# A change to a kernel

A Trainium2 kernel in raw Bass. Each change is traced through the code before it is run; then its result is given, and at the end why.

## The inputs

From the reference program:

~~~python
kernel_name = 'mk_adj_preln_d2_adj_r2_b6f35d'
~~~

The reference program's inputs, by name, type and shape:

~~~text
x: float32 [16, 512, 384]
adj: bool [16, 512, 512]
L0_gnn_W: float32 [12, 384, 32]
L0_gnn_b: float32 [32]
L0_gnn_w_src: float32 [12, 32, 1]
L0_gnn_w_dst: float32 [12, 32, 1]
L0_gnn_H_w: float32 [384, 384]
L0_gnn_H_b: float32 [384]
L1_gnn_Wq: float32 [384, 384]
L1_gnn_bq: float32 [384]
L1_gnn_Wk: float32 [384, 384]
L1_gnn_bk: float32 [384]
L1_gnn_Wv: float32 [384, 384]
L1_gnn_bv: float32 [384]
L1_gnn_Wf: float32 [384, 384]
L1_gnn_bf: float32 [384]
~~~

## The kernel

This version passes the check below. Parts that the changes do not touch are left out, as marked.

~~~python
from contextlib import ExitStack
import concourse.bass as bass
from concourse import mybir
F32, F32R, BF16, U8 = mybir.dt.float32, mybir.dt.float32r, mybir.dt.bfloat16, mybir.dt.uint8
ALU = mybir.AluOpType
ACT = mybir.ActivationFunctionType
AX_X = mybir.AxisListType.X
P = 128
NBATCH, N, D = 16, 512, 384
NT = N // P
KT = D // P
GH, GE = 12, 32
PAIRS = GH // 2
AH, AE = 6, 64
APAIRS = AH // 2
EPS = 1e-5
SLOPE = 0.2
# ... lines 18 to 21 left out
        self.parity = c % 2
# ... lines 23 to 29 left out
        self.sem, self.per_batch = sem, per_batch
        self.credit = 2 * per_batch
    def done(self, batch, n):
        return batch.j * (2 * self.per_batch) + ((batch.c + 2) * self.per_batch + n)
# ... lines 34 to 37 left out
    def sem(self, batch):
        return self.sems[batch.parity]
    def done(self, batch):
        return batch.half() * (16 * self.count) + 32 * self.count
# ... lines 42 to 52 left out
def graph_phase(nc, x, adj, w, b, w_src, w_dst, h_w, h_b, x1):
    with ExitStack() as ctx:
        def sb(name, shape, dt=F32):
            return ctx.enter_context(nc.sbuf_tensor("g_" + name, shape, dt))
        def sem(name):
            return ctx.enter_context(nc.semaphore("g_" + name))
        def steps(name, per_batch):
            return Steps(sem(name), per_batch)
        ident = sb("ident", [P, P])
        identb = sb("identb", [P, P], BF16)
        w_hi, w_lo = sb("w_hi", [P, KT, D], F32R), sb("w_lo", [P, KT, D], F32R)
        hw_hi, hw_lo = sb("hw_hi", [P, KT, D], F32R), sb("hw_lo", [P, KT, D], F32R)
        wsd = sb("wsd", [P, KT, P])
        select = sb("select", [P, GH, P], F32R)
        ones_r = sb("ones_r", [P, P], F32R)
        hb_rows = sb("hb_rows", [P, D], F32R)
        hb32 = sb("hb32", [P, D])
        bias1 = sb("bias1", [P, D])
        minus_half = sb("minus_half", [P, NT])
        xin = [sb(f"xin{i}", [P, NT, D]) for i in range(2)]
        xh = [sb(f"xh{i}", [P, NT, D]) for i in range(2)]
        adj8 = [sb(f"adj8_{i}", [P, NT, N], U8) for i in range(2)]
        adjb = sb("adjb", [P, NT, N], BF16)
        adjT = [sb(f"adjT{i}", [P, NT, N], BF16) for i in range(2)]
        deg = sb("deg", [P, NT])
        lone = [sb(f"lone{i}", [P, NT]) for i in range(2)]
        stats = sb("stats", [P, NT, 6])
# ... lines 80 to 86 stand in the diff
        th = sb("th", [P, NT, D])
        hs = sb("hs", [P, NT, D])
        gate = [sb(f"gate{i}", [P, NT, D]) for i in range(2)]
        thT = sb("thT", [P, KT, N])
        ext = sb("ext", [P, 8])
        s_clip = sb("s_clip", [P, N])
        g_row = sb("g_row", [P, N])
        g_rows = [sb(f"g_rows{i}", [P, N], F32R) for i in range(2)]
        qb_rows = sb("qb_rows", [P, N])
        qb = [sb(f"qb{i}", [P, NT, 44]) for i in range(2)]
        h2 = [sb(f"h2_{i}", [P, NT, GH, GE + 1]) for i in range(2)]
        hmean = [sb(f"hmean{i}", [P, D]) for i in range(2)]
# ... lines 99 to 106 left out
        feat = [sb(f"feat{i}", [P, NT, D]) for i in range(2)]
        ex = sb("ex", [P, NT, D])
# ... lines 109 to 111 left out
        ps_f = [ctx.enter_context(nc.psum_tensor(f"g_ps_f{i}", [P, 512], F32)) for i in range(3)]
        weights_in, consts_in = sem("weights_in"), sem("consts_in")
# ... lines 114 to 120 stand in the diff
        adj_cast = steps("adj_cast", NT)
        stat_done = steps("stat_done", NT)
        mv_done = steps("mv_done", NT)
        var_eps = steps("var_eps", 1)
        rstd_done = steps("rstd_done", 1)
        shift_done = steps("shift_done", 1)
        h0_done = steps("h0_done", NT)
        xh_done = steps("xh_done", 1)
        hT_ready = steps("hT_ready", KT)
        hi_done = steps("hi_done", KT)
        lo_done = steps("lo_done", KT)
        adjT_ready = steps("adjT_ready", NT)
        adjT_done = steps("adjT_done", NT)
# ... lines 134 to 136 left out
        h_ready = steps("h_ready", NT)
        th_done = steps("th_done", NT)
        hs_done = steps("hs_done", NT)
        z_ready = steps("z_ready", NT)
# ... lines 141 to 146 stand in the diff
        ext_done = steps("ext_done", 7)
        clip_done = steps("clip_done", 1)
        qbrow_done = steps("qbrow_done", 2)
        grow_done = steps("grow_done", 1)
        ghi_done = steps("ghi_done", 1)
        glo_done = steps("glo_done", 1)
        qbT_ready = steps("qbT_ready", 1)
        qb_done = steps("qb_done", 1)
        h2_done = steps("h2_done", 2)
        g_ready = steps("g_ready", GH)
        g_done = steps("g_done", GH)
        prob_done = steps("prob_done", GH * NT)
        prob_used = steps("prob_used", GH * NT)
        oT_done = steps("oT_done", PAIRS)
        out_ready = steps("out_ready", PAIRS)
        dn_done = steps("dn_done", PAIRS)
# ... lines 163 to 179 stand in the diff
        place = {use[0]: n for n, use in enumerate(front_uses)}
        def bank(name, i=0):
            return ps_f[place[(name, i)] % 3]
        def wait_bank(pe, batch, name, i=0):
            n = place[(name, i)] - 3
            for done, count in front_uses[n % len(front_uses)][1:]:
                pe.wait_ge(done.sem, done.done(batch, count if n >= 0 else count - done.per_batch))
# ... lines 187 to 189 left out
        def _(sp):
# ... lines 191 to 195 left out
            def load(batch):
                p = batch.parity
                sp.wait_ge(adj_cast.sem, adj_cast.done(batch, -NT))
                sp.sem_inc(alone_sp, 1)
                sp.dma_start(adj8[p][:, :, :], adj[batch.index, :, :].rearrange("(t p) m -> p t m", p=P)
                             ).then_inc(adj_in.sem(batch), 16)
                sp.wait_ge(h0_done.sem, h0_done.done(batch, -NT))
                sp.sem_inc(alone_sp, 1)
                sp.wait_ge(xh_done.sem, xh_done.done(batch, -1))
                sp.sem_inc(alone_sp, 1)
# ... lines 206 to 212 stand in the diff
            def slot(att, front, tail):
                if front is not None:
                    load(front)
                if tail is not None:
                    store(tail)
            run_slots(sp, slot)
            for c in (NBATCH - 2, NBATCH - 1):
                sp.wait_ge(x1_out.sem(Batch(0, c)), x1_out.done(Batch(0, c)))
# ... lines 221 to 227 stand in the diff
            pool.memset(wsd[:, :, :], 0.0).then_inc(const_made, 1)
            pool.memset(hb32[:, :], 0.0).then_inc(const_made, 1)
            pool.wait_ge(const_made, 4)
            pool.affine_select(out=ident[:, :], in_=ident[:, :], compare_op=ALU.not_equal, fill=1.0,
                               base=0, pattern=[[-1, P]], channel_multiplier=1).then_inc(const_made, 1)
            pool.affine_select(out=self32[:, :, :], in_=self32[:, :, :], compare_op=ALU.not_equal, fill=1.0,
                               base=0, pattern=[[-1, GH], [0, P]], channel_multiplier=1).then_inc(const_made, 1)
# ... lines 235 to 239 left out
            for r in range(4):
                for src, at in ((w_src, 0), (w_dst, 32), (w_dst, 64)):
                    cols = flat[GE * r:GE * (r + 1), r + at:r + at + 2 * (P + 4) + 1:P + 4]
                    pool.dma_start(cols, src.rearrange("(q r) e o -> r e (q o)", r=4)[r, :, :],
                                   allow_slow_non_contiguous=True).then_inc(consts_in, 16)
            pool.dma_start(hb32[0:1, :], h_b.rearrange("(o n) -> o n", o=1)).then_inc(consts_in, 16)
            pool.dma_start(hb32[32:33, :], h_b.rearrange("(o n) -> o n", o=1)).then_inc(consts_in, 16)
            pool.dma_start(bias1[:, :].rearrange("p (a e) -> p a e", a=GH),
# ... lines 248 to 270 stand in the diff
            act.activation(hw_hi[:, :, :], stage[:, 1], ACT.Identity).then_inc(const_hi, 1)
            act.wait_ge(const_made, 8)
            act.activation(select[:, :, :], self32[:, :, :], ACT.Identity).then_inc(const_hi, 1)
            act.activation(identb[:, :], ident[:, :], ACT.Identity).then_inc(const_hi, 1)
            def front_cast(f):
                p = f.parity
                act.wait_ge(adj_in.sem(f), adj_in.done(f))
                act.wait_ge(adjT_ready.sem, adjT_ready.done(f, 0))
                act.wait_ge(lone_done.sem, lone_done.done(f, 0))
                for t in range(NT):
# ... lines 281 to 294 stand in the diff
                act.wait_ge(cshi_done.sem, cshi_done.done(f, 0))
                for k in range(KT):
# ... lines 297 to 330 stand in the diff
                act.wait_ge(ext_done.sem, ext_done.done(f, 7))
                act.wait_ge(qbT_ready.sem, qbT_ready.done(f, 0))
                act.activation(qb_rows[32:32 + GH, :], rows[32:32 + GH, :], ACT.Exp,
                               bias=ext[32:32 + GH, 2:3], scale=SLOPE - 1.0).then_inc(qbrow_done.sem, 1)
                act.activation(qb_rows[64:64 + GH, :], rows[64:64 + GH, :], ACT.Exp,
                               bias=ext[64:64 + GH, 3:4]).then_inc(qbrow_done.sem, 1)
                act.wait_ge(clip_done.sem, clip_done.done(f, 1))
                act.wait_ge(glo_done.sem, glo_done.done(f, 0))
# ... lines 339 to 345 stand in the diff
                act.activation(g_all[:, h % 4], ps_g[h % 2][:, :], ACT.Copy).then_inc(g_done.sem, 1)
            def slot(att, f, tail):
                if att is not None:
                    spread(att, 0)
                    spread(att, 1)
                for pr in range(PAIRS):
# ... lines 352 to 371 stand in the diff
            for s in (hT_ready, adjT_ready, h_ready, z_ready, hm_ready, thT_ready, rows_ready, qbT_ready,
                      g_ready, prob_used, out_ready):
                pe.sem_inc(s.sem, s.credit)
# ... lines 375 to 378 left out
            def split_product(out, pairs, bias=None):
                terms = []
                for a_hi, a_lo, b_hi, b_lo in pairs:
                    terms += [(a_hi, b_hi), (a_hi, b_lo), (a_lo, b_hi)]
                if bias is not None:
                    terms.append(bias)
                for n, (lhs, rhs) in enumerate(terms):
                    mm = pe.matmul(out, lhs, rhs, start=n == 0, stop=n == len(terms) - 1)
                return mm
            def front_transpose(f):
                for k in range(KT):
                    wait_bank(pe, f, "hT", k)
# ... lines 391 to 398 stand in the diff
                    pe.wait_ge(adj_cast.sem, adj_cast.done(f, NT))
                    for t in range(NT):
# ... lines 401 to 418 stand in the diff
                split_product(bank("hm")[:, 0:D], [(cs_hi[:, k], cs_lo[:, k], w_hi[:, k], w_lo[:, k])
                                                   for k in range(KT)]).then_inc(hm_ready.sem, 1)
            def front_thT(f):
                for k in range(KT):
                    wait_bank(pe, f, "thT", k)
                    for t in range(NT):
                        pe.wait_ge(th_done.sem, th_done.done(f, t + 1))
                        mm = pe.transpose(bank("thT", k)[:, t * P:(t + 1) * P], th[:, t, k * P:(k + 1) * P],
                                          ident[:, :])
                    mm.then_inc(thT_ready.sem, 1)
            def front_rows(f):
                wait_bank(pe, f, "rows")
                pe.wait_ge(thT_done.sem, thT_done.done(f, KT))
                for k in range(KT):
                    mm = pe.matmul(bank("rows")[:, :], wsd[:, k], thT[:, k], start=k == 0, stop=k == KT - 1)
                mm.then_inc(rows_ready.sem, 1)
            def front_qbT(f):
                wait_bank(pe, f, "qbT")
                pe.wait_ge(qbrow_done.sem, qbrow_done.done(f, 2))
                for t in range(NT):
# ... lines 439 to 445 stand in the diff
                    pe.wait_ge(glo_done.sem, glo_done.done(b, 1))
                pe.wait_ge(g_done.sem, g_done.done(b, h - 1))
                pe.matmul(ps_g[h % 2][:, :], select[:, h], g_rows[b.parity][:, :], start=True, stop=True
                          ).then_inc(g_ready.sem, 1)
            def turn(b, pr):
                pe.wait_ge(oT_done.sem, oT_done.done(b, pr + 1))
                pe.wait_ge(feat_done.sem, feat_done.done(b, pr))
                for t in range(NT):
                    mm = pe.transpose(ps_t[:, t], oT[pr % 2][:, t * P:(t + 1) * P], ident[:, :])
                mm.then_inc(out_ready.sem, 1)
            def slot(att, f, tail):
# ... lines 457 to 459 left out
                for pr in range(PAIRS):
                    if att is not None:
# ... lines 462 to 464 left out
                        if pr == 0:
                            pe.wait_ge(h2_done.sem, h2_done.done(att, 2))
                        pe.wait_ge(oT_done.sem, oT_done.done(att, pr - 1))
                        for m in range(NT):
                            for a in range(2):
                                h = 2 * pr + a
                                n = 8 * pr + 2 * m + a
                                pe.wait_ge(prob_done.sem, prob_done.done(att, n + 1))
# ... lines 473 to 488 stand in the diff
            dve.memset(g_rows[1][:, :].bitcast(F32), 0.0).then_inc(const_lo, 1)
            dve.memset(ps_o[0][:, :], 0.0).then_inc(const_lo, 1)
            dve.memset(ps_o[1][:, :], 0.0).then_inc(const_lo, 1)
            dve.memset(ones_r[:, :].bitcast(F32), 1.0).then_inc(const_lo, 1)
            dve.wait_ge(const_hi, 4)
            dve.tensor_tensor(w_lo[:, :, :], stage[:, 0], w_hi[:, :, :], ALU.subtract).then_inc(const_lo, 1)
            dve.tensor_tensor(hw_lo[:, :, :], stage[:, 1], hw_hi[:, :, :], ALU.subtract).then_inc(const_lo, 1)
# ... lines 496 to 503 left out
            def front_norm(f):
                p = f.parity
                dve.wait_ge(x_in.sem(f), x_in.done(f))
                for t in range(NT):
                    dve.bn_stats(stats[:, t], xin[p][:, t]).then_inc(stat_done.sem, 1)
                dve.wait_ge(rstd_done.sem, rstd_done.done(f, 0))
                dve.wait_ge(shift_done.sem, shift_done.done(f, 0))
                for t in range(NT):
                    dve.wait_ge(stat_done.sem, stat_done.done(f, t + 1))
                    dve.sem_inc(alone_dve, 1)
# ... lines 514 to 519 stand in the diff
                                         op0=ALU.mult, op1=ALU.mult).then_inc(shift_done.sem, 1)
            def front_transposed(f):
                dve.wait_ge(z_ready.sem, z_ready.done(f, 0))
                for k in range(KT):
# ... lines 524 to 529 stand in the diff
                                  ).then_inc(lone_done.sem, 1)
                dve.wait_ge(cshi_done.sem, cshi_done.done(f, 1))
                dve.scalar_tensor_tensor(out=cs_lo[:, :, :],
                                         in0=colsum[:, :].unsqueeze(2).broadcast_to([P, KT, P]),
                                         scalar=1.0 / N, in1=cs_hi[:, :, :], op0=ALU.mult, op1=ALU.subtract
                                         ).then_inc(cslo_done.sem, 1)
            def front_rows(f):
                rows = bank("rows")
# ... lines 538 to 554 left out
                dve.tensor_scalar(s_clip[0:GH, :], rows[0:GH, :], ext[0:GH, 4:5], ext[0:GH, 5:6],
                                  ALU.max, ALU.min).then_inc(clip_done.sem, 1)
            def front_split_g(f):
                p = f.parity
                dve.wait_ge(grow_done.sem, grow_done.done(f, 1))
                dve.wait_ge(g_ready.sem, g_ready.done(f, -GH))
                dve.tensor_copy(g_rows[p][0:GH, :], g_row[0:GH, :]).then_inc(ghi_done.sem, 1)
# ... lines 562 to 589 stand in the diff
                        dve.wait_ge(prob_used.sem, prob_used.done(b, n - 7))
                        dve.scalar_tensor_tensor(out=prob[:, n % 8], in0=g_all[:, h % 4],
                                                 scalar=qb[p][:, m, h:h + 1], in1=adjT[p][:, m],
                                                 op0=ALU.max, op1=ALU.mult).then_inc(prob_done.sem, 1)
            def normalise(b, pr):
                p = b.parity
# ... lines 596 to 603 left out
                dve.wait_ge(feat_done.sem, feat_done.done(b, pr))
                dve.reciprocal(rdn[:, :, :], dn[:, :, :]).then_inc(rdn_done.sem, 1)
                dve.wait_ge(rdn_done.sem, rdn_done.done(b, pr + 1))
                out = feat[p][:, :, 64 * pr:64 * (pr + 1)].rearrange("p t (a e) -> p t a e", a=2)
                src = ps_t[:, :, :].rearrange("p t (a c) -> p t a c", a=2)[:, :, :, 0:GE]
                dve.tensor_tensor(out, src, rdn[:, :, :].unsqueeze(3).broadcast_to([P, NT, 2, GE]),
                                  ALU.mult).then_inc(feat_done.sem, 1)
            def tail_sum(b):
# ... lines 612 to 654 stand in the diff
        def sb(name, shape, dt=F32):
            return ctx.enter_context(nc.sbuf_tensor("a_" + name, shape, dt))
        def sem(name):
            return ctx.enter_context(nc.semaphore("a_" + name))
        def steps(name, per_batch):
            return Steps(sem(name), per_batch)
        ident = sb("ident", [P, P])
        w_hi = [sb(f"w_hi{i}", [P, KT, D], F32R) for i in range(4)]
        w_lo = [sb(f"w_lo{i}", [P, KT, D], F32R) for i in range(4)]
        b_cols = sb("b_cols", [P, 3, KT])
        bf_rows = sb("bf_rows", [P, D], F32R)
        ones_r = sb("ones_r", [P, P], F32R)
        select = sb("select", [P, P], F32R)
        minus_half = sb("minus_half", [P, NT])
# ... lines 669 to 672 left out
        mv = sb("mv", [P, NT, 2])
        rstd = sb("rstd", [P, NT])
        shift = sb("shift", [P, NT])
        hT_hi, hT_lo = sb("hT_hi", [P, KT, N], F32R), sb("hT_lo", [P, KT, N], F32R)
# ... lines 677 to 708 left out
        alone_sp, alone_dve, alone_pool = sem("alone_sp"), sem("alone_dve"), sem("alone_pool")
# ... lines 710 to 717 left out
        var_eps = steps("var_eps", 1)
        rstd_done = steps("rstd_done", 1)
        shift_done = steps("shift_done", 1)
        h1_done = steps("h1_done", NT)
        hT_ready = steps("hT_ready", KT)
# ... lines 723 to 736 left out
        rdn_done = steps("rdn_done", APAIRS)
# ... lines 738 to 754 left out
        def bank(name, i):
            return ps_f[place[(name, i)] % 2]
        def wait_bank(pe, batch, name, i):
            n = place[(name, i)]
            last = n - 2 if n >= 2 else max(m for m in range(len(front_uses)) if m % 2 == n)
            for done, count in front_uses[last][1:]:
                pe.wait_ge(done.sem, done.done(batch, count if n >= 2 else count - done.per_batch))
# ... lines 762 to 807 left out
            def slot(att, f, tail):
                if tail is not None:
                    load_residual(tail)
                if f is not None:
                    load(f)
                    for g in range(APAIRS - 1):
                        place_pair(f, g)
                if tail is not None:
                    store(tail)
                if f is not None:
                    place_pair(f, APAIRS - 1)
# ... lines 819 to 842 left out
            def slot(att, f, tail):
                if f is not None:
                    pool.wait_ge(var_eps.sem, var_eps.done(f, 1))
                    pool.wait_ge(h1_done.sem, h1_done.done(f, 0))
                    pool.wait_ge(shift_done.sem, shift_done.done(f, 0))
                    pool.tensor_tensor(rstd[:, :], mv[:, :, 1], minus_half[:, :], ALU.pow
                                       ).then_inc(rstd_done.sem, 1)
                    pool.wait_ge(adj_in.sem, adj_in.done(f, 16))
                    pool.wait_ge(max_done.sem, max_done.done(f, -AH * NT))
                    pool.sem_inc(alone_pool, 1)
                    pool.tensor_scalar(mask[f.parity][:, :, :], adj8[:, :, :], -NEG, NEG, ALU.mult, ALU.add
                                       ).then_inc(mask_done.sem, 1)
# ... lines 855 to 867 left out
            def front_norm(f):
                act.wait_ge(shift_done.sem, shift_done.done(f, 1))
                act.wait_ge(x_in.sem, x_in.done(f, 16))
                for t in range(NT):
                    act.activation(h1[:, t], h1[:, t], ACT.Relu, bias=shift[:, t:t + 1],
                                   scale=rstd[:, t:t + 1]).then_inc(h1_done.sem, 1)
# ... lines 874 to 946 left out
            def split_product(out, pairs, bias=None):
                terms = []
                for a_hi, a_lo, b_hi, b_lo in pairs:
                    terms += [(a_hi, b_hi), (a_hi, b_lo), (a_lo, b_hi)]
                if bias is not None:
                    terms.append(bias)
                for n, (lhs, rhs) in enumerate(terms):
                    mm = pe.matmul(out, lhs, rhs, start=n == 0, stop=n == len(terms) - 1)
                return mm
# ... lines 956 to 1070 left out
            def front_norm(f):
                dve.wait_ge(x_in.sem, x_in.done(f, 16))
                for t in range(NT):
                    dve.bn_stats(stats[:, t], h1[:, t]).then_inc(stat_done.sem, 1)
                dve.wait_ge(rstd_done.sem, rstd_done.done(f, 0))
                dve.wait_ge(shift_done.sem, shift_done.done(f, 0))
                for t in range(NT):
                    dve.wait_ge(stat_done.sem, stat_done.done(f, t + 1))
                    dve.sem_inc(alone_dve, 1)
                    dve.bn_aggr(mv[:, t], stats[:, t]).then_inc(mv_done.sem, 1)
                dve.wait_ge(mv_done.sem, mv_done.done(f, NT))
                dve.tensor_scalar(mv[:, :, 1], mv[:, :, 1], EPS, None, ALU.add).then_inc(var_eps.sem, 1)
                dve.wait_ge(rstd_done.sem, rstd_done.done(f, 1))
                dve.wait_ge(h1_done.sem, h1_done.done(f, 0))
                dve.scalar_tensor_tensor(out=shift[:, :], in0=mv[:, :, 0], scalar=-1.0, in1=rstd[:, :],
                                         op0=ALU.mult, op1=ALU.mult).then_inc(shift_done.sem, 1)
# ... lines 1087 to 1189 left out
~~~

## The check

Each version is built for the chip and then run in the instruction-level simulator with its race detector on. The run must end, and the outputs must be finite and agree with the reference within bounds. A version can fail by a data race, a semaphore race, a deadlock, NaN or inf, wrong values, a read of memory that it has not written, or a refusal by the build. The simulator fills memory that was never written with NaN and refuses most reads of bytes that still belong to an earlier tile.

## Change 1, to the kernel above

~~~diff
--- before.py
+++ after.py
@@ -80,7 +80,7 @@
         mv = sb("mv", [P, NT, 2])
         rstd = sb("rstd", [P, NT])
         shift = sb("shift", [P, NT])
-        h0 = [sb(f"h0_{i}", [P, NT, D]) for i in range(2)]
+        h0 = sb("h0", [P, NT, D])
         hT_hi, hT_lo = sb("hT_hi", [P, KT, N], F32R), sb("hT_lo", [P, KT, N], F32R)
         colsum = sb("colsum", [P, KT])
         cs_hi, cs_lo = sb("cs_hi", [P, KT, P], F32R), sb("cs_lo", [P, KT, P], F32R)
@@ -114,7 +114,7 @@
         const_made = sem("const_made")
         const_hi = sem("const_hi")
         const_lo = sem("const_lo")
-        alone_sp, alone_dve = sem("alone_sp"), sem("alone_dve")
+        alone_sp, alone_dve, alone_pool = sem("alone_sp"), sem("alone_dve"), sem("alone_pool")
         x_in = Transfers([sem("x_in0"), sem("x_in1")])
         adj_in = Transfers([sem("adj_in0"), sem("adj_in1")])
         x1_out = Transfers([sem("x1_out0"), sem("x1_out1")])
@@ -141,6 +141,9 @@
         gate_done = steps("gate_done", NT)
         hm_ready = steps("hm_ready", 1)
         hm_done = steps("hm_done", 1)
+        blend_done = steps("blend_done", 3)
+        hs_biased = steps("hs_biased", 1)
+        hm_biased = steps("hm_biased", 1)
         thT_ready = steps("thT_ready", KT)
         thT_done = steps("thT_done", KT)
         rows_ready = steps("rows_ready", 1)
@@ -163,17 +166,17 @@
         rdn_done = steps("rdn_done", PAIRS)
         feat_done = steps("feat_done", PAIRS)
         mean_added = steps("mean_added", NT)
-        bias_added = steps("bias_added", 1)
         ex_done = steps("ex_done", 1)
-        mix_done = steps("mix_done", 4)
+        mix_done = steps("mix_done", 2)
+        x1_done = steps("x1_done", 1)
         front_uses = (
             [(("hT", k), (hi_done, k + 1), (lo_done, k + 1)) for k in range(KT)]
+            + [(("h", t), (th_done, t + 1), (hs_done, t + 1)) for t in range(NT)]
+            + [(("thT", k), (thT_done, k + 1)) for k in range(KT)]
             + [(("adjT", t), (adjT_done, t + 1)) for t in range(NT)]
-            + [(("h", t), (th_done, t + 1), (hs_done, t + 1)) for t in range(NT)]
             + [(("z", t), (gate_done, t + 1)) for t in range(NT)]
+            + [(("rows", 0), (clip_done, 1), (qbrow_done, 2))]
             + [(("hm", 0), (hm_done, 1))]
-            + [(("thT", k), (thT_done, k + 1)) for k in range(KT)]
-            + [(("rows", 0), (clip_done, 1), (qbrow_done, 2))]
             + [(("qbT", 0), (qb_done, 1))]
         )
         assert len(front_uses) % 3 == 0
@@ -206,7 +209,7 @@
                 sp.dma_start(xin[p][:, :, :], x[batch.index, :, :].rearrange("(t p) d -> p t d", p=P)
                              ).then_inc(x_in.sem(batch), 16)
             def store(batch):
-                sp.wait_ge(mix_done.sem, mix_done.done(batch, 4))
+                sp.wait_ge(x1_done.sem, x1_done.done(batch, 1))
                 sp.sem_inc(alone_sp, 1)
                 sp.dma_start(x1[batch.index, :, :].rearrange("(t p) d -> p t d", p=P),
                              feat[batch.parity][:, :, :]).then_inc(x1_out.sem(batch), 16)
@@ -221,7 +224,7 @@
                 sp.sem_inc(alone_sp, 1)
         @block.gpsimd
         def _(pool):
-            for s in (rstd_done, xh_done):
+            for s in (rstd_done, xh_done, blend_done, hs_biased, hm_biased, h2_done, x1_done):
                 pool.sem_inc(s.sem, s.credit)
             pool.memset(ident[:, :], 0.0).then_inc(const_made, 1)
             pool.memset(self32[:, :, :], 0.0).then_inc(const_made, 1)
@@ -248,23 +251,64 @@
                            b.rearrange("(o a e) -> o a e", o=1, a=1).broadcast_to([P, GH, GE])
                            ).then_inc(consts_in, 16)
             pool.wait_ge(const_made, 8)
-            def slot(att, front, tail):
-                if front is not None:
-                    pool.wait_ge(var_eps.sem, var_eps.done(front, 1))
-                    pool.wait_ge(h0_done.sem, h0_done.done(front, 0))
-                    pool.wait_ge(shift_done.sem, shift_done.done(front, 0))
-                    pool.tensor_tensor(rstd[:, :], mv[:, :, 1], minus_half[:, :], ALU.pow
-                                       ).then_inc(rstd_done.sem, 1)
-                    pool.wait_ge(h0_done.sem, h0_done.done(front, NT))
-                    pool.wait_ge(mix_done.sem, mix_done.done(front, -4))
-                    p = front.parity
-                    pool.tensor_tensor(xh[p][:, :, :], xin[p][:, :, :], h0[p][:, :, :], ALU.add
-                                       ).then_inc(xh_done.sem, 1)
+            def front_norm(f):
+                pool.wait_ge(var_eps.sem, var_eps.done(f, 1))
+                pool.wait_ge(h0_done.sem, h0_done.done(f, 0))
+                pool.wait_ge(shift_done.sem, shift_done.done(f, 0))
+                pool.tensor_tensor(rstd[:, :], mv[:, :, 1], minus_half[:, :], ALU.pow
+                                   ).then_inc(rstd_done.sem, 1)
+                pool.wait_ge(hs_done.sem, hs_done.done(f, NT))
+                pool.tensor_tensor(hs[:, :, :], hs[:, :, :], bias1[:, :].unsqueeze(1).broadcast_to([P, NT, D]),
+                                   ALU.add).then_inc(hs_biased.sem, 1)
+            def front_blend(f):
+                p = f.parity
+                pool.wait_ge(h0_done.sem, h0_done.done(f, NT))
+                pool.wait_ge(x1_done.sem, x1_done.done(f, -1))
+                pool.tensor_tensor(xh[p][:, :, :], xin[p][:, :, :], h0[:, :, :], ALU.add
+                                   ).then_inc(xh_done.sem, 1)
+                pool.wait_ge(gate_done.sem, gate_done.done(f, NT))
+                pool.sem_inc(alone_pool, 1)
+                pool.tensor_scalar(gate[p][:, :, :], gate[p][:, :, :], 0.5, 0.5, ALU.mult, ALU.add
+                                   ).then_inc(blend_done.sem, 1)
+                pool.wait_ge(blend_done.sem, blend_done.done(f, 1))
+                pool.wait_ge(hT_ready.sem, hT_ready.done(f, KT))
+                pool.wait_ge(xh_done.sem, xh_done.done(f, 1))
+                pool.tensor_tensor(h0[:, :, :], h0[:, :, :], gate[p][:, :, :], ALU.mult
+                                   ).then_inc(blend_done.sem, 1)
+                pool.wait_ge(blend_done.sem, blend_done.done(f, 2))
+                pool.tensor_tensor(xh[p][:, :, :], xh[p][:, :, :], h0[:, :, :], ALU.subtract
+                                   ).then_inc(blend_done.sem, 1)
+                pool.wait_ge(hm_done.sem, hm_done.done(f, 1))
+                pool.tensor_tensor(hmean[p][:, :], hmean[p][:, :], bias1[:, :], ALU.add
+                                   ).then_inc(hm_biased.sem, 1)
+            def front_h2(f):
+                p = f.parity
+                pool.wait_ge(hs_biased.sem, hs_biased.done(f, 1))
+                pool.wait_ge(qb_done.sem, qb_done.done(f, 1))
+                pool.wait_ge(prob_used.sem, prob_used.done(f, -GH * NT))
+                pool.tensor_tensor(h2[p][:, :, :, 0:GE],
+                                   hs[:, :, :].rearrange("p t (h e) -> p t h e", h=GH),
+                                   qb[p][:, :, 32:32 + GH].unsqueeze(3).broadcast_to([P, NT, GH, GE]),
+                                   ALU.mult).then_inc(h2_done.sem, 1)
+                pool.tensor_copy(h2[p][:, :, :, GE], qb[p][:, :, 32:32 + GH]).then_inc(h2_done.sem, 1)
+            def tail_add(b):
+                pool.wait_ge(mix_done.sem, mix_done.done(b, 2))
+                pool.wait_ge(blend_done.sem, blend_done.done(b, 3))
+                pool.tensor_tensor(feat[b.parity][:, :, :], feat[b.parity][:, :, :], xh[b.parity][:, :, :],
+                                   ALU.add).then_inc(x1_done.sem, 1)
+            def slot(att, f, tail):
+                if f is not None:
+                    front_norm(f)
+                if tail is not None:
+                    tail_add(tail)
+                if f is not None:
+                    front_blend(f)
+                    front_h2(f)
             run_slots(pool, slot)
         @block.scalar
         def _(act):
             for s in (adj_cast, h0_done, hi_done, adjT_done, cshi_done, th_done, hs_done, gate_done,
-                      hm_done, thT_done, qbrow_done, grow_done, g_done, oT_done, ex_done):
+                      hm_done, thT_done, qbrow_done, grow_done, qb_done, g_done, oT_done, ex_done):
                 act.sem_inc(s.sem, s.credit)
             act.wait_ge(weights_in, 32)
             act.activation(w_hi[:, :, :], stage[:, 0], ACT.Identity).then_inc(const_hi, 1)
@@ -281,14 +325,12 @@
                     act.activation(adjb[:, t], adj8[p][:, t], ACT.Copy, accum_out=deg[:, t:t + 1]
                                    ).then_inc(adj_cast.sem, 1)
             def front_norm(f):
-                p = f.parity
                 act.wait_ge(shift_done.sem, shift_done.done(f, 1))
-                act.wait_ge(mix_done.sem, mix_done.done(f, -4))
-                for t in range(NT):
-                    act.activation(h0[p][:, t], xin[p][:, t], ACT.Relu, bias=shift[:, t:t + 1],
+                act.wait_ge(blend_done.sem, blend_done.done(f, 0))
+                for t in range(NT):
+                    act.activation(h0[:, t], xin[f.parity][:, t], ACT.Relu, bias=shift[:, t:t + 1],
                                    scale=rstd[:, t:t + 1]).then_inc(h0_done.sem, 1)
             def front_transposed(f):
-                p = f.parity
                 act.wait_ge(z_ready.sem, z_ready.done(f, 0))
                 act.wait_ge(lo_done.sem, lo_done.done(f, 0))
                 act.wait_ge(cslo_done.sem, cslo_done.done(f, 0))
@@ -297,34 +339,38 @@
                     act.wait_ge(hT_ready.sem, hT_ready.done(f, k + 1))
                     act.activation(hT_hi[:, k], bank("hT", k)[:, :], ACT.Identity,
                                    accum_out=colsum[:, k:k + 1]).then_inc(hi_done.sem, 1)
-                act.wait_ge(prob_done.sem, prob_done.done(f, -GH * NT))
-                for t in range(NT):
-                    act.wait_ge(adjT_ready.sem, adjT_ready.done(f, t + 1))
-                    act.activation(adjT[p][:, t], bank("adjT", t)[:, 0:N // 2].bitcast(BF16), ACT.Copy
-                                   ).then_inc(adjT_done.sem, 1)
+            def front_colsum(f):
                 act.wait_ge(hi_done.sem, hi_done.done(f, KT))
                 act.wait_ge(hm_ready.sem, hm_ready.done(f, 0))
                 act.activation(cs_hi[:, :, :], colsum[:, :].unsqueeze(2).broadcast_to([P, KT, P]),
                                ACT.Identity, scale=1.0 / N).then_inc(cshi_done.sem, 1)
-            def front_linear(f):
-                p = f.parity
+            def front_h(f):
                 act.wait_ge(thT_ready.sem, thT_ready.done(f, 0))
                 act.wait_ge(h2_done.sem, h2_done.done(f, 0))
                 for t in range(NT):
                     act.wait_ge(h_ready.sem, h_ready.done(f, t + 1))
                     act.activation(th[:, t], bank("h", t)[:, 0:D], ACT.Tanh).then_inc(th_done.sem, 1)
                     act.activation(hs[:, t], bank("h", t)[:, 0:D], ACT.Copy).then_inc(hs_done.sem, 1)
-                for t in range(NT):
-                    act.wait_ge(z_ready.sem, z_ready.done(f, t + 1))
-                    act.activation(gate[p][:, t], bank("z", t)[:, 0:D], ACT.Tanh, scale=0.5
-                                   ).then_inc(gate_done.sem, 1)
-                act.wait_ge(hm_ready.sem, hm_ready.done(f, 1))
-                act.activation(hmean[p][:, :], bank("hm")[:, 0:D], ACT.Copy).then_inc(hm_done.sem, 1)
             def front_thT(f):
                 act.wait_ge(rows_ready.sem, rows_ready.done(f, 0))
                 for k in range(KT):
                     act.wait_ge(thT_ready.sem, thT_ready.done(f, k + 1))
                     act.activation(thT[:, k], bank("thT", k)[:, :], ACT.Copy).then_inc(thT_done.sem, 1)
+            def front_z(f):
+                act.wait_ge(x1_done.sem, x1_done.done(f, -1))
+                for t in range(NT):
+                    act.wait_ge(z_ready.sem, z_ready.done(f, t + 1))
+                    act.activation(gate[f.parity][:, t], bank("z", t)[:, 0:D], ACT.Tanh, scale=0.5
+                                   ).then_inc(gate_done.sem, 1)
+            def front_mean(f):
+                act.wait_ge(hm_ready.sem, hm_ready.done(f, 1))
+                act.activation(hmean[f.parity][:, :], bank("hm")[:, 0:D], ACT.Copy).then_inc(hm_done.sem, 1)
+            def front_adjT(f):
+                act.wait_ge(prob_done.sem, prob_done.done(f, -GH * NT))
+                for t in range(NT):
+                    act.wait_ge(adjT_ready.sem, adjT_ready.done(f, t + 1))
+                    act.activation(adjT[f.parity][:, t], bank("adjT", t)[:, 0:N // 2].bitcast(BF16), ACT.Copy
+                                   ).then_inc(adjT_done.sem, 1)
             def front_rows(f):
                 rows = bank("rows")
                 act.wait_ge(rows_ready.sem, rows_ready.done(f, 1))
@@ -339,7 +385,20 @@
                 act.wait_ge(ghi_done.sem, ghi_done.done(f, 0))
                 act.activation(g_row[0:GH, :], s_clip[0:GH, :], ACT.Exp, bias=ext[0:GH, 6:7],
                                scale=1.0 - SLOPE).then_inc(grow_done.sem, 1)
-            front = [front_norm, front_transposed, front_linear, front_thT, front_rows]
+            def front_qb(f):
+                act.wait_ge(qbT_ready.sem, qbT_ready.done(f, 1))
+                act.wait_ge(prob_done.sem, prob_done.done(f, -GH * NT))
+                act.wait_ge(h2_done.sem, h2_done.done(f, -2))
+                turned = bank("qbT")[:, :].rearrange("p (t c) -> p t c", t=NT)
+                act.activation(qb[f.parity][:, :, :], turned[:, :, 32:76], ACT.Copy).then_inc(qb_done.sem, 1)
+            def tail_exp(b):
+                act.wait_ge(mean_added.sem, mean_added.done(b, NT))
+                act.wait_ge(mix_done.sem, mix_done.done(b, 0))
+                act.activation(ex[:, :, :], feat[b.parity][:, :, :], ACT.Exp, bias=-1.0
+                               ).then_inc(ex_done.sem, 1)
+            front_before = [[front_norm], [], [front_cast, front_colsum], [], [front_rows], []]
+            front_after = [[front_transposed], [front_h], [front_thT, front_adjT, front_z], [front_mean],
+                           [front_qb], []]
             def spread(b, h):
                 act.wait_ge(g_ready.sem, g_ready.done(b, h + 1))
                 act.wait_ge(prob_done.sem, prob_done.done(b, 8 * (h // 2 - 1)))
@@ -352,20 +411,19 @@
                     if att is not None and pr + 1 < PAIRS:
                         spread(att, 2 * pr + 2)
                         spread(att, 2 * pr + 3)
-                    if f is not None and pr == 0:
-                        front_cast(f)
-                    if tail is not None and pr == 0:
-                        act.wait_ge(bias_added.sem, bias_added.done(tail, 1))
-                        act.wait_ge(mix_done.sem, mix_done.done(tail, 0))
-                        act.activation(ex[:, :, :], feat[tail.parity][:, :, :], ACT.Exp, bias=-1.0
-                                       ).then_inc(ex_done.sem, 1)
-                    if f is not None and pr < len(front):
-                        front[pr](f)
+                    if tail is not None and pr == 2:
+                        tail_exp(tail)
+                    if f is not None:
+                        for step in front_before[pr]:
+                            step(f)
                     if att is not None:
                         act.wait_ge(prob_used.sem, prob_used.done(att, 8 * (pr + 1)))
                         act.wait_ge(out_ready.sem, out_ready.done(att, pr - 1))
                         act.activation(oT[pr % 2][:, :], ps_o[pr % 2][:, :], ACT.Copy
                                        ).then_inc(oT_done.sem, 1)
+                    if f is not None:
+                        for step in front_after[pr]:
+                            step(f)
             run_slots(act, slot)
         @block.tensor
         def _(pe):
@@ -391,8 +449,9 @@
                     for t in range(NT):
                         pe.wait_ge(h0_done.sem, h0_done.done(f, t + 1))
                         mm = pe.transpose(bank("hT", k)[:, t * P:(t + 1) * P],
-                                          h0[f.parity][:, t, k * P:(k + 1) * P], ident[:, :])
+                                          h0[:, t, k * P:(k + 1) * P], ident[:, :])
                     mm.then_inc(hT_ready.sem, 1)
+            def front_adjT(f):
                 for m in range(NT):
                     wait_bank(pe, f, "adjT", m)
                     out = bank("adjT", m)[:, 0:N // 2].bitcast(BF16)
@@ -401,18 +460,22 @@
                         mm = pe.transpose(out[:, t * P:(t + 1) * P], adjb[:, t, m * P:(m + 1) * P],
                                           identb[:, :])
                     mm.then_inc(adjT_ready.sem, 1)
-            def front_linear(f):
+            def front_linear(f, name, r_hi, r_lo, ready):
                 pe.wait_ge(hi_done.sem, hi_done.done(f, KT))
                 pe.wait_ge(lo_done.sem, lo_done.done(f, KT))
-                for name, r_hi, r_lo, ready in (("h", w_hi, w_lo, h_ready), ("z", hw_hi, hw_lo, z_ready)):
-                    for t in range(NT):
-                        wait_bank(pe, f, name, t)
-                        cols = slice(t * P, (t + 1) * P)
-                        split_product(bank(name, t)[:, 0:D],
-                                      [(hT_hi[:, k, cols], hT_lo[:, k, cols], r_hi[:, k], r_lo[:, k])
-                                       for k in range(KT)],
-                                      bias=(ones_r[:, :], hb_rows[:, :]) if name == "z" else None,
-                                      ).then_inc(ready.sem, 1)
+                for t in range(NT):
+                    wait_bank(pe, f, name, t)
+                    cols = slice(t * P, (t + 1) * P)
+                    split_product(bank(name, t)[:, 0:D],
+                                  [(hT_hi[:, k, cols], hT_lo[:, k, cols], r_hi[:, k], r_lo[:, k])
+                                   for k in range(KT)],
+                                  bias=(ones_r[:, :], hb_rows[:, :]) if name == "z" else None,
+                                  ).then_inc(ready.sem, 1)
+            def front_h(f):
+                front_linear(f, "h", w_hi, w_lo, h_ready)
+            def front_z(f):
+                front_linear(f, "z", hw_hi, hw_lo, z_ready)
+            def front_mean(f):
                 pe.wait_ge(cshi_done.sem, cshi_done.done(f, 1))
                 pe.wait_ge(cslo_done.sem, cslo_done.done(f, 1))
                 wait_bank(pe, f, "hm")
@@ -439,7 +502,8 @@
                     mm = pe.transpose(bank("qbT")[:, t * P:(t + 1) * P], qb_rows[:, t * P:(t + 1) * P],
                                       ident[:, :])
                 mm.then_inc(qbT_ready.sem, 1)
-            front = [None, front_transpose, front_linear, front_thT, front_rows, front_qbT]
+            front = [[front_transpose], [front_h], [front_thT, front_adjT, front_z], [front_rows, front_mean],
+                     [front_qbT], []]
             def spread(b, h):
                 if h == 0:
                     pe.wait_ge(ghi_done.sem, ghi_done.done(b, 1))
@@ -473,16 +537,17 @@
                                 pe.matmul(ps_o[pr % 2][64 * a:64 * a + GE + 1, :],
                                           h2[att.parity][:, m, h], prob[:, n % 8],
                                           start=m == 0, stop=m == NT - 1).then_inc(prob_used.sem, 1)
-                    if f is not None and front[pr] is not None:
-                        front[pr](f)
+                    if f is not None:
+                        for step in front[pr]:
+                            step(f)
                     if att is not None:
                         turn(att, pr)
             run_slots(pe, slot)
         @block.vector
         def _(dve):
             for s in (stat_done, mv_done, var_eps, shift_done, lo_done, lone_done, cslo_done, ext_done,
-                      clip_done, ghi_done, glo_done, qb_done, h2_done, prob_done, dn_done, rdn_done,
-                      feat_done, mean_added, bias_added, mix_done):
+                      clip_done, ghi_done, glo_done, prob_done, dn_done, rdn_done, feat_done, mean_added,
+                      mix_done):
                 dve.sem_inc(s.sem, s.credit)
             dve.memset(qb_rows[:, :], 0.0).then_inc(const_lo, 1)
             dve.memset(g_rows[0][:, :].bitcast(F32), 0.0).then_inc(const_lo, 1)
@@ -514,6 +579,7 @@
                     dve.bn_aggr(mv[:, t], stats[:, t]).then_inc(mv_done.sem, 1)
                 dve.wait_ge(mv_done.sem, mv_done.done(f, NT))
                 dve.tensor_scalar(mv[:, :, 1], mv[:, :, 1], EPS, None, ALU.add).then_inc(var_eps.sem, 1)
+            def front_shift(f):
                 dve.wait_ge(rstd_done.sem, rstd_done.done(f, 1))
                 dve.wait_ge(h0_done.sem, h0_done.done(f, 0))
                 dve.scalar_tensor_tensor(out=shift[:, :], in0=mv[:, :, 0], scalar=-1.0, in1=rstd[:, :],
@@ -524,6 +590,7 @@
                     dve.wait_ge(hi_done.sem, hi_done.done(f, k + 1))
                     dve.tensor_tensor(hT_lo[:, k], bank("hT", k)[:, :], hT_hi[:, k], ALU.subtract
                                       ).then_inc(lo_done.sem, 1)
+            def front_colsum(f):
                 dve.wait_ge(adj_cast.sem, adj_cast.done(f, NT))
                 dve.wait_ge(mean_added.sem, mean_added.done(f, -NT))
                 dve.tensor_scalar(lone[f.parity][:, :], deg[:, :], 0.0, None, ALU.is_equal
@@ -562,28 +629,14 @@
                 dve.wait_ge(ghi_done.sem, ghi_done.done(f, 1))
                 dve.tensor_tensor(g_rows[p][32:32 + GH, :], g_row[0:GH, :], g_rows[p][0:GH, :],
                                   ALU.subtract).then_inc(glo_done.sem, 1)
-            def front_h2(f):
-                p = f.parity
-                front_split_g(f)
-                dve.wait_ge(qbT_ready.sem, qbT_ready.done(f, 1))
-                turned = bank("qbT")[:, :].rearrange("p (t c) -> p t c", t=NT)
-                dve.tensor_copy(qb[p][:, :, :], turned[:, :, 32:76]).then_inc(qb_done.sem, 1)
-                dve.wait_ge(qb_done.sem, qb_done.done(f, 1))
-                dve.wait_ge(hs_done.sem, hs_done.done(f, NT))
-                dve.wait_ge(prob_used.sem, prob_used.done(f, -GH * NT))
-                dve.tensor_tensor(h2[p][:, :, :, 0:GE],
-                                  hs[:, :, :].rearrange("p t (h e) -> p t h e", h=GH),
-                                  qb[p][:, :, 32:32 + GH].unsqueeze(3).broadcast_to([P, NT, GH, GE]),
-                                  ALU.mult).then_inc(h2_done.sem, 1)
-                dve.tensor_copy(h2[p][:, :, :, GE], qb[p][:, :, 32:32 + GH]).then_inc(h2_done.sem, 1)
-            front = [front_norm, front_transposed, None, None, front_rows, front_h2]
-            def probabilities(b, pr):
+            def probabilities(b, pr, part):
                 p = b.parity
-                dve.wait_ge(g_done.sem, g_done.done(b, 2 * pr + 2))
-                if pr == 0:
+                if part == 0:
+                    dve.wait_ge(g_done.sem, g_done.done(b, 2 * pr + 2))
+                if pr == 0 and part == 0:
                     dve.wait_ge(adjT_done.sem, adjT_done.done(b, NT))
                     dve.wait_ge(qb_done.sem, qb_done.done(b, 1))
-                for m in range(NT):
+                for m in range(2 * part, 2 * part + 2):
                     for a in range(2):
                         h = 2 * pr + a
                         n = 8 * pr + 2 * m + a
@@ -612,43 +665,38 @@
                 p = b.parity
                 y = feat[p]
                 dve.wait_ge(feat_done.sem, feat_done.done(b, PAIRS))
-                dve.wait_ge(hm_done.sem, hm_done.done(b, 1))
+                dve.wait_ge(hm_biased.sem, hm_biased.done(b, 1))
                 for t in range(NT):
                     dve.scalar_tensor_tensor(out=y[:, t], in0=hmean[p][:, :], scalar=lone[p][:, t:t + 1],
                                              in1=y[:, t], op0=ALU.mult, op1=ALU.add
                                              ).then_inc(mean_added.sem, 1)
-                dve.wait_ge(mean_added.sem, mean_added.done(b, NT))
-                dve.tensor_tensor(y[:, :, :], y[:, :, :], bias1[:, :].unsqueeze(1).broadcast_to([P, NT, D]),
-                                  ALU.add).then_inc(bias_added.sem, 1)
             def tail_mix(b):
-                p = b.parity
-                y = feat[p]
-                def mix(n, **kw):
-                    dve.wait_ge(mix_done.sem, mix_done.done(b, n))
-                    dve.scalar_tensor_tensor(**kw).then_inc(mix_done.sem, 1)
+                y = feat[b.parity]
                 dve.wait_ge(ex_done.sem, ex_done.done(b, 1))
-                mix(0, out=y[:, :, :], in0=ex[:, :, :], scalar=1.0, in1=y[:, :, :], op0=ALU.min, op1=ALU.max)
-                mix(1, out=y[:, :, :], in0=y[:, :, :], scalar=-1.0, in1=h0[p][:, :, :],
-                    op0=ALU.add, op1=ALU.subtract)
-                dve.wait_ge(gate_done.sem, gate_done.done(b, NT))
-                mix(2, out=y[:, :, :], in0=gate[p][:, :, :], scalar=1.0, in1=y[:, :, :],
-                    op0=ALU.add, op1=ALU.mult)
-                dve.wait_ge(xh_done.sem, xh_done.done(b, 1))
-                mix(3, out=y[:, :, :], in0=y[:, :, :], scalar=0.5, in1=xh[p][:, :, :],
-                    op0=ALU.mult, op1=ALU.add)
+                dve.scalar_tensor_tensor(out=y[:, :, :], in0=ex[:, :, :], scalar=1.0, in1=y[:, :, :],
+                                         op0=ALU.min, op1=ALU.max).then_inc(mix_done.sem, 1)
+                dve.wait_ge(mix_done.sem, mix_done.done(b, 1))
+                dve.wait_ge(blend_done.sem, blend_done.done(b, 1))
+                dve.scalar_tensor_tensor(out=y[:, :, :], in0=y[:, :, :], scalar=-1.0,
+                                         in1=gate[b.parity][:, :, :], op0=ALU.add, op1=ALU.mult
+                                         ).then_inc(mix_done.sem, 1)
+            front = [[front_norm, front_shift, None], [None, front_transposed, None], [None, None, None],
+                     [None, None, front_colsum], [None, front_rows, None], [None, front_split_g, None]]
             def slot(att, f, tail):
                 for pr in range(PAIRS):
-                    if att is not None:
-                        probabilities(att, pr)
+                    for part in range(3):
+                        if f is not None and front[pr][part] is not None:
+                            front[pr][part](f)
+                        if part < 2 and att is not None:
+                            probabilities(att, pr, part)
                     if pr == 0 and tail is not None:
                         normalise(tail, PAIRS - 1)
-                        tail_sum(tail)
-                    if pr == 1 and tail is not None:
-                        tail_mix(tail)
                     if pr > 0 and att is not None:
                         normalise(att, pr - 1)
-                    if f is not None and front[pr] is not None:
-                        front[pr](f)
+                    if pr == 1 and tail is not None:
+                        tail_sum(tail)
+                    if pr == 2 and tail is not None:
+                        tail_mix(tail)
             run_slots(dve, slot)
 def dense_phase(nc, x1, adj, w_q, b_q, w_k, b_k, w_v, b_v, w_f, b_f, out):
     with ExitStack() as ctx:
~~~

### Trace

1. The hunks, in order.
- `h0` goes from two buffers to one.
- `alone_pool` is added.
- `blend_done` (3), `hs_biased` and `hm_biased` are added.
- `bias_added` goes, `mix_done` shrinks from 4 to 2, and `x1_done` is new. `front_uses` is reordered over the three `ps_f` banks.
- SP `store` waits `x1_done`.
- Pool takes new credits and the functions `front_norm`, `front_blend`, `front_h2`, `tail_add` (on `hs`, `xh`, `gate`, `h0`, `hmean`, `h2`, `feat`).
- ACT takes the `qb_done` credit, its front is split into more steps, and `front_qb` and `tail_exp` are added.
- PE splits its front into lists per `pr`.
- DVE loses `front_h2`, splits `probabilities` into two parts, and shortens `tail_sum` and `tail_mix`.

2. Banks. The list has 3+4+3+4+4+1+1+1 = 21 uses, so the assert holds. Places: hT 0-2, h 3-6, thT 7-9, adjT 10-13, z 14-17, rows 18, hm 19, qbT 20. PE issues hT; h; thT, adjT, z; rows, hm; qbT, which is the same order. `rows` (bank 0) waits on place 15, z1: `gate_done` 2. `hm` (bank 1) waits z2. `qbT` (bank 2) waits z3. The next batch's hT0..2 have n = -3..-1, so they wait on `clip_done`/`qbrow_done`, `hm_done` and `qb_done` of the previous batch. The bank of `qbT` is now read by ACT only, and `qb_done` is that read. In `hT` DVE follows ACT through `hi_done`. No bank has an unguarded reader.

3. Credits. `qb_done` moves to ACT's list, `h2_done` to Pool's; both leave DVE's. All five Pool-produced new or moved steps are in Pool's loop, and `bias_added` is gone from every printed line. Each step has one incrementing engine, so no wait can be met by a foreign increment.

4. Is the single `h0` safe? ACT writes after `blend_done.done(f, 0)`, all three blends of f-1. Before the second blend Pool waited `hT_ready` KT (the transposes that read h0) and `xh_done`; the third blend is the last reader. `tail_mix` no longer reads h0. Inside Pool, gate is awaited by blend 1, the new h0 by blend 2, and xh by `xh_done`.

5. `hs`: ACT writes it after `h2_done.done(f, 0)`, both increments of f-1; Pool adds bias after `hs_done` 4 and reads it in h2 after `hs_biased`. `th` still comes from the bank, without bias. `h2[p]` waits `prob_used` of f-2. `qb[p]` waits in `front_qb` for `prob_done` of f-2 and `h2_done.done(f, -2)`, which cover both readers.

6. `gate[p]`: `front_z` waits `x1_done.done(f, -1)`, that is batch f-2's `tail_add`, itself after `mix_done` 2, the last gate reader. `xh[p]` has the same wait on Pool. `feat`: `tail_add` waits `mix_done` 2 and `blend_done` 3; SP stores after `x1_done`. The guard of feat against the older store lies in left-out lines of `normalise`.

7. `hmean[p]`: `front_mean(f)` shows no wait for the reader `tail_sum(f-2)`. Is it a race? On ACT, `tail_exp(f-2)` at pr 2 waited `mean_added` NT, and `front_mean(f)` is at pr 3, so the write is behind it. When there is no tail there is no earlier reader. `lone[p]` waits `mean_added.done(f, -NT)`, and its DVE write at pr 3 follows `tail_sum` at pr 1.

8. `bias1` is now read by Pool. Its DMA is counted in `consts_in`, and the waiter is left out (496-503 or 375-378). Pool's first read waits `hs_done`, behind ACT, PE's first products and their constants, and behind DVE's `var_eps`. The printed lines show no gap, but the wait itself is not printed.

9. Deadlock, a middle slot (f, att = f-1, tail = f-2).
- pr 0: DVE stats, probabilities part 0 (g_done 2 from ACT's first spreads), `front_shift` needs Pool's rstd. Pool left slot f-1 after `front_h2(f-1)`, which needs only `qb_done(f-1)` and old `prob_used`. ACT writes h0, then oT after `prob_used` 8, then hT_hi. PE transposes in between.
- pr 1: DVE `front_transposed` needs hi, given at ACT pr 0; part 1 n = 12..15 needs `prob_used` 5..8, given. ACT oT, then `front_h`. DVE normalises att pair 0, then `tail_sum`.
- pr 2: ACT `tail_exp` needs `mean_added`, done; then oT, thT, adjT, z. `front_z` waits `x1_done(f-2)`: Pool passed `front_norm` after `hs_done` and waits `mix_done`, from DVE's `tail_mix` at pr 2, which needs `ex_done` and `out_ready` 2, from PE's turn at pr 1. None of these needs z. The chain is open.
- pr 3: PE `front_mean` waits `cslo_done`, from DVE part 2, issued after both probability parts and before `normalise(att, 2)`. PE's turn for pair 2 came before, so no cycle.
- pr 4: ACT `front_rows` precedes oT and needs `ext_done` 7 from DVE's middle step; that needs `rows_ready` from PE pr 3. PE qbT needs `qbrow_done`, given; `front_qb` follows.
- pr 5: `front_split_g` needs `grow_done`, given at pr 4.

10. Ends. In the first slot the credits satisfy the waits for earlier batches on `blend_done`, `x1_done` and `h2_done`. In the last, with f None, `tail_exp`, `tail_mix`, `tail_add` and `store` still run in their order.

11. Values. Before: (elu - h0)·(1+tanh)·0.5 + x + h0. Now gate = 0.5·tanh + 0.5; xh = x + h0 - h0·gate; y = (y - 1)·gate; sum equal. Bias: for a node with neighbours the weights divide to one, so bias inside h2 yields +bias1 once. A lone node has zero weighted sum and takes lone·(hmean + bias1), again once. The column 32 of h2 is still plain qb, so the denominator has no bias.

12. DVE same-engine hazards. `tail_mix` reads y after `ex_done`, which follows `mean_added` on ACT; the second operation waits `mix_done` 1 and `blend_done` 1. `tail_sum` waits `feat_done` 6 and `hm_biased`.

13. Legality. Pool's new operands are all SBUF (`hs`, `bias1`, `xh`, `gate`, `h0`, `hmean`, `h2`, `qb`, `feat`), as the skill's PSUM page demands. The h2 product has four dimensions with a step-0 operand, the same shape DVE took. Space falls by 6 KiB per partition. Net four more semaphores.

14. Weighing: no fault was met on the printed lines. The riskiest new access is the single `h0` rewritten by ACT, closed by `act.wait_ge(blend_done.sem, blend_done.done(f, 0))`; next is `hmean`, closed through `tail_exp`. What remains uncertain is the unprinted wait for `bias1`. The forecast is a pass.

Verdict before the run: it passes the check (chance of passing: 84 in 100).

### Result

The version passed the check.

## Why change 1 passed

A near version deadlocked:

~~~text
DeadlockException: Deadlock detected!
simulate(): machine quiescent with 27 timeline(s) still parked — deadlock:
  core 0 I-106: parked on SemWait { wait: SyncWait { sync_type: semaphore, id: 164, ant_name: Some("g_x1_done"), wait_mode: sem_ge_reg, wait_value: None, wait_reg: Some("SP_tmp_96") }, receive_overhead_ns: 0 }
  core 0 I-2045: parked on SemWait { wait: SyncWait { sync_type: semaphore, id: 134, ant_name: Some("g_gate_done"), wait_mode: sem_ge_reg, wait_value: None, wait_reg: Some("PE_tmp_1767") }, receive_overhead_ns: 29 }
[cut]
~~~

From that version to this one:

~~~diff
--- before.py
+++ after.py
@@ -252,6 +252,5 @@
                            ).then_inc(consts_in, 16)
             pool.wait_ge(const_made, 8)
-            def front_residual(f):
-                p = f.parity
+            def front_norm(f):
                 pool.wait_ge(var_eps.sem, var_eps.done(f, 1))
                 pool.wait_ge(h0_done.sem, h0_done.done(f, 0))
@@ -259,8 +258,4 @@
                 pool.tensor_tensor(rstd[:, :], mv[:, :, 1], minus_half[:, :], ALU.pow
                                    ).then_inc(rstd_done.sem, 1)
-                pool.wait_ge(h0_done.sem, h0_done.done(f, NT))
-                pool.wait_ge(x1_done.sem, x1_done.done(f, -1))
-                pool.tensor_tensor(xh[p][:, :, :], xin[p][:, :, :], h0[:, :, :], ALU.add
-                                   ).then_inc(xh_done.sem, 1)
                 pool.wait_ge(hs_done.sem, hs_done.done(f, NT))
                 pool.tensor_tensor(hs[:, :, :], hs[:, :, :], bias1[:, :].unsqueeze(1).broadcast_to([P, NT, D]),
@@ -268,4 +263,8 @@
             def front_blend(f):
                 p = f.parity
+                pool.wait_ge(h0_done.sem, h0_done.done(f, NT))
+                pool.wait_ge(x1_done.sem, x1_done.done(f, -1))
+                pool.tensor_tensor(xh[p][:, :, :], xin[p][:, :, :], h0[:, :, :], ALU.add
+                                   ).then_inc(xh_done.sem, 1)
                 pool.wait_ge(gate_done.sem, gate_done.done(f, NT))
                 pool.sem_inc(alone_pool, 1)
@@ -300,5 +299,5 @@
             def slot(att, f, tail):
                 if f is not None:
-                    front_residual(f)
+                    front_norm(f)
                 if tail is not None:
                     tail_add(tail)
~~~

The version passes because Pool waits for `x1_done` only after it has itself queued the add that raises it. In a middle slot the front is batch f and the tail is f-2. `x1_done.done(f, -1)` asks for the increment of f-2, and only Pool's `tail_add` gives it. Here `slot` runs `front_norm(f)`, `tail_add(tail)`, then `front_blend(f)`, whose `pool.wait_ge(x1_done.sem, x1_done.done(f, -1))` guards the rewrite of `xh[p]`. `front_norm` waits for nothing that depends on that add.

The near version had the same wait inside `front_residual`, called before `tail_add(tail)`. Pool's stream would then stop on an increment queued behind it on Pool. This rule, that a stream cannot pass its own wait, comes from the code and the in-order queue.

The message fits. SP I-106 is parked on `g_x1_done`, which is `store`'s wait. PE I-2045 is parked on `g_gate_done`, likely a `wait_bank`, because ACT's `front_z` also waits `x1_done.done(f, -1)` before it writes `gate`. Pool's own parked wait falls in the cut part, so that link is likely rather than printed. The credits satisfy the wait in the first two batches, so the stall comes at the first slot that has a tail.

The trace in hindsight. The forecast was right. Step 9 decided it: it put `front_norm`, then `tail_add`, and followed `mix_done` back to PE's turn without needing z. It tested ACT's `x1_done` wait, but not Pool's own in `front_blend`, whose place after `tail_add` is what keeps the queue open; step 6 only noted that wait as guarding `xh[p]`, and step 14 ranked `h0` riskiest.

Step 9 is false in "needs only `qb_done(f-1)` and old `prob_used`": `front_h2` also waits `hs_biased.done(f, 1)`, given earlier by Pool itself, so the conclusion stands.

Step 8 (`bias1`) and step 6 (the `feat` guard) rested on left-out lines. The pass shows no fault there in the simulator; a chip was not run.

To carry over. When a guard on a reused buffer is a wait for a semaphore that the same engine raises, check that in the slot's order the raising instruction for that older batch is queued before the wait, beyond the batches covered by credits.
